# A change to a kernel

A Trainium2 kernel in raw Bass. Each change is traced through the code before it is run; then its result is given, and at the end why.

## The inputs

From the reference program:

~~~python
kernel_name = 'mk_adaln_ffn_d2_seqx_r8_ae1ce8'
~~~

The reference program's inputs, by name, type and shape:

~~~text
x: float32 [64, 32, 512]
cond_128: float32 [64, 128]
fside_S_0: float32 [32]
L0_cond_W0: float32 [128, 128]
L0_cond_b0: float32 [128]
L0_cond_W1: float32 [128, 128]
L0_cond_b1: float32 [128]
L0_cond_W2: float32 [128, 8]
L0_cond_b2: float32 [8]
L0_cond_weight: float32 [8, 32, 32, 1]
L0_cond_bias_k: float32 [8, 32]
L0_ffn_gate_q: int32 [1376, 512]
L0_ffn_gate_scale: float32 [1376]
L0_ffn_gate_A: float32 [512, 32]
L0_ffn_gate_B: float32 [32, 1376]
L0_ffn_up_q: int32 [1376, 512]
L0_ffn_up_scale: float32 [1376]
L0_ffn_up_A: float32 [512, 32]
L0_ffn_up_B: float32 [32, 1376]
L0_ffn_down_q: int32 [512, 1376]
L0_ffn_down_scale: float32 [512]
L0_ffn_down_A: float32 [1376, 32]
L0_ffn_down_B: float32 [32, 512]
L1_cond_weight: float32 [32, 8, 9]
L1_cond_c_weight: float32 [32, 128]
L1_ffn_weight: float32 [512, 512]
~~~

## The kernel

This version passes the check below. Parts that the changes do not touch are left out, as marked.

~~~python
from contextlib import ExitStack
import concourse.bass as bass
from concourse import mybir
F32 = mybir.dt.float32
F32R = mybir.dt.float32r
BF16 = mybir.dt.bfloat16
I32 = mybir.dt.int32
ACT = mybir.ActivationFunctionType
ALU = mybir.AluOpType
AX_X = mybir.AxisListType.X
P = 128
B, S, H = 64, 32, 512
TOKENS = B * S
I = 1376
R = 32
EXPERTS = 8
TAPS, PAD = 9, 4
CONV_GROUPS = 4
Q_ZERO, Q_STEP, LR_SCALE = 7.5, 0.005, 0.02
FP8_MAX, AMAX_MIN = 448.0, 1e-12
HC = H // P
IC = -(-I // P)
GROUPS = TOKENS // P
GB = P // S
TILE = 512
TILES = TOKENS // TILE
TG = TILE // P
PHASES = H // P
SHIFTS = 3
Q = 2 * GB
CG = S // CONV_GROUPS
STEPS = (1,) + (2,) * (GROUPS // 2 - 1) + (1,)
RING = 8
XT = 4
CONV_AFTER = (3, 3, 2, 8)
CONV_FROM = tuple(sum(CONV_AFTER[:j]) for j in range(TG))
XMAX, WMAX = PHASES * GROUPS, PHASES * GROUPS + 2
W_SPREAD = 5
W_STEPS = 4
ROUND_SCALE, ROUND_MIN = 2.0 ** 20, 1.5 * 2.0 ** 14
COND_WIDTHS = (B, P, P, EXPERTS, 1, 1, EXPERTS)
COND_AT = tuple(sum(COND_WIDTHS[:n]) for n in range(len(COND_WIDTHS)))
COND_COLS = sum(COND_WIDTHS)
OB = P // S
def width(ic):
    return min(P, I - ic * P)
def build(nc, x, cond_pack, cond_w, bias_k, gate_q, up_q, gate_s, up_s,
          lr_a, gate_b, up_b, down_q, down_s, down_a, down_b, conv_w, ctx_w, fside, ffn_w,
          batch_mask, ident_in, sel_in, turned, out):
    with ExitStack() as ctx:
        def sb(name, shape, dt, stack=ctx):
            return stack.enter_context(nc.sbuf_tensor(name, shape, dt))
        def sem(name):
            return ctx.enter_context(nc.semaphore(name))
        ps = ctx.enter_context(nc.psum_tensor("ps", [P, 8, 512], F32))
        x_nat = sb("x_nat", [P, GROUPS, H], F32)
# ... lines 57 to 61 left out
        ident = sb("ident", [P, P], F32)
        ones = sb("ones", [P, P], F32)
        y_buf = sb("y_buf", [P, 2, H], F32)
# ... lines 65 to 68 left out
        down_w = sb("down_w", [P, IC, H], F32R)
        gate_b4 = sb("gate_b4", [P, I], F32R)
        up_b4 = sb("up_b4", [P, I], F32R)
        down_b4 = sb("down_b4", [P, H], F32R)
        lr_a_w = sb("lr_a_w", [P, HC, 2, 2, R], F32R)
        down_a_w = sb("down_a_w", [P, IC, 2, R], F32R)
        down_sb = sb("down_sb", [P, H], F32)
        agg_b = sb("agg_b", [P, TOKENS], F32)
        mix = sb("mix", [P, GROUPS, P], F32)
        a_buf = sb("a_buf", [P, 2, TILE], F32)
        b_buf = sb("b_buf", [P, 2, TILE], F32)
        sel = sb("sel", [P, 2, P], F32R)
        gate_sc = sb("gate_sc", [P, IC], F32)
        up_sc = sb("up_sc", [P, IC], F32)
        t_part = sb("t_part", [P, 2, R], F32)
        t_rep = sb("t_rep", [P, 2, 4, R], F32)
        t4d = sb("t4d", [P, 2, P], F32R)
        phase1 = ExitStack()
        gate_w = sb("gate_w", [P, HC * I], F32R, phase1)
        up_w = sb("up_w", [P, HC * I], F32R, phase1)
        h_hi = sb("h_hi", [P, IC, TILE], F32R, phase1)
        h_lo = sb("h_lo", [P, IC, TILE], F32R, phase1)
        phase1.close()
# ... lines 92 to 177 left out
        q_mm, l_mm = sem("q_mm"), sem("l_mm")
        ag_ready, au_ready = sem("ag_ready"), sem("au_ready")
        g_ready, u_ready = sem("g_ready"), sem("u_ready")
        silu_ready, h_ready = sem("silu_ready"), sem("h_ready")
        h_hi_ready, h_lo_ready = sem("h_hi_ready"), sem("h_lo_ready")
        down_mm = sem("down_mm")
        part_ready, rep_ready, rep_tr = sem("part_ready"), sem("rep_ready"), sem("rep_tr")
        t4d_hi_ready, t4d_lo_ready = sem("t4d_hi_ready"), sem("t4d_lo_ready")
        down_l_mm = sem("down_l_mm")
        yq_ready, y_ready, x2_ready = sem("yq_ready"), sem("y_ready"), sem("x2_ready")
        stage_hi_ready, stage_lo_ready = sem("stage_hi_ready"), sem("stage_lo_ready")
        stored = sem("stored")
        xt_in = [sem(f"xt_in{n}") for n in range(XT)]
# ... lines 191 to 206 left out
        def slot_width(n):
            kind, ic = slots[n]
            return H if kind == "down" else HC * width(ic)
        def slot(n):
            return x_nat[:, GROUPS - RING + n % RING, 0:slot_width(n)].bitcast(I32)
        def slot_dram(n):
            kind, ic = slots[n]
            a = {"gate": gate_q, "up": up_q, "down": down_q}[kind]
            return a[:, H * ic:H * ic + slot_width(n)]
        def slot_weights(n):
            kind, ic = slots[n]
            w = {"gate": gate_w[:], "up": up_w[:], "down": down_w[:].rearrange("p c n -> p (c n)")}[kind]
            return w[:, H * ic:H * ic + slot_width(n)]
        def bank(ic, n):
            return 4 * (ic % 2) + n
# ... lines 222 to 225 left out
        def by_chunk(ap, k):
            return ap[:, 0:k * H].rearrange("p (c q) -> p c q", c=HC)
        def conv_out(g, part):
            banks = ps[:, 2 * (g % 2):2 * (g % 2) + 2, :].rearrange("p k (b m n) -> p (k b) m n", b=2, m=2)
            return banks[:, :, part, :]
        def plain(ap):
            return ap.bitcast(F32)
        def x_tile(dram, t):
            return dram[t * TILE:(t + 1) * TILE, :].rearrange("(g p) h -> p g h", p=P)
        def spread_mix(copy, q, args):
            for b in range(GB):
                src = ps[q * S:(q + 1) * S, 5, :].rearrange("p (o g b) -> p b g o", g=GROUPS, b=GB)[:, b]
                dst = mix[b * S:(b + 1) * S, :, b * S:(b + 1) * S].rearrange("p g (o q) -> p q g o", q=OB)[:, q]
                last = copy(dst, src, *args)
            return last
        block = ctx.enter_context(nc.Block())
        @block.sync
        def _(sp):
# ... lines 244 to 252 left out
            def load_slot(n):
                if n >= RING:
                    sp.wait_ge(q_ready, n - RING + 1)
                sp.dma_start(slot(n), slot_dram(n)).then_inc(q_in[n % RING], 16)
# ... lines 257 to 277 left out
            def store(g):
                sp.wait_ge(stage_hi_ready, g + 1)
                sp.wait_ge(stage_lo_ready, g + 1)
                sp.dma_start(turned[g].rearrange("m p h -> p m h"), plain(stage[:])).then_inc(stored, 16)
            def load(g):
                sp.wait_ge(stored, 16 * (g + 1))
                if g < XT:
                    sp.wait_ge(q_mm, 2 * TILES * IC)
                    sp.wait_ge(xt_zero, XT)
                else:
                    sp.wait_ge(conv_mm, g - XT + 1)
                sp.dma_start(plain(xt[g % XT][:, :, 1:P + 1]),
                             turned[g].rearrange("m (b c) (k n) -> (c k) (m b) n", b=GB, n=P)).then_inc(xt_in[g % XT], 16)
            for g in range((TILES - 1) * TG):
                if g == (TILES - 1) * TG - 1:
                    sp.wait_ge(cond_mm, TILES * HC)
                    sp.dma_start(ffn_f, ffn_w).then_inc(ffn_in, 16)
                store(g)
            for g in range(XT):
                load(g)
            for j in range(TG):
                for g in range(CONV_FROM[j] + XT, min(CONV_FROM[j] + CONV_AFTER[j] + XT, GROUPS)):
                    if j == TG - 1 and g == GROUPS - 2:
                        store(GROUPS - 1)
                    load(g)
                if j < TG - 1:
                    store((TILES - 1) * TG + j)
            for n, (g, k) in enumerate(steps):
                sp.wait_ge(o_ready, n + 1)
# ... lines 307 to 311 left out
        def _(pe):
            mm = nc.tensor.matmul
            pe.wait_ge(cond_in, 16)
            mm(ps[:, 0, 0:B], w0_sb, cond_sb, start=True, stop=True).then_inc(h0_mm, 1)
            pe.wait_ge(h0_act, 1)
            mm(ps[:, 1, 0:B], w1_sb, h0[:], start=True, stop=True).then_inc(h1_mm, 1)
# ... lines 318 to 324 left out
            for o in range(S // OB):
                last = mm(ps[:, 5, o * B:(o + 1) * B], cond_w_sb[:, o, :], att_t[:], start=True, stop=True)
            last.then_inc(mix_mm, 1)
            def mixed_bias(t):
                mm(ps[:, 4 + t, :], ones[0:EXPERTS, :],
                   att_bias[:].rearrange("k b s -> k (b s)")[:, t * TILE:(t + 1) * TILE],
                   start=True, stop=True).then_inc(aggb_mm, 1)
            pe.wait_ge(const_set, 1)
            pe.wait_ge(att_ready, 2)
            mixed_bias(0)
            def condition(t):
                pe.wait_ge(x_in[t], 16)
                for c in range(HC):
                    for g in range(t * TG, (t + 1) * TG):
                        last = mm(ps[:, c, (g % TG) * P:(g % TG + 1) * P], x_nat[:, g, c * P:(c + 1) * P],
                                  mix[:, g, :], start=True, stop=True)
                    last.then_inc(cond_mm, 1)
                    yield
            def down_low_rank_turn(t, j):
                n = t * TG + j
                pe.wait_ge(rep_ready, n + 1)
                nc.tensor.transpose(ps[:, 6 + j % 2, P:2 * P], t_rep[:, j % 2].rearrange("p m r -> p (m r)"),
                                    ident[:]).then_inc(rep_tr, 1)
            def down_low_rank(t, j):
                n = t * TG + j
                pe.wait_ge(t4d_hi_ready, n + 1)
                pe.wait_ge(t4d_lo_ready, n + 1)
                mm(ps[:, 6 + j % 2, :], t4d[:, j % 2, :], down_b4[:], start=True, stop=True).then_inc(down_l_mm, 1)
            def down(t, j):
                if j == 0:
                    pe.wait_ge(u_ready, t * IC + IC - 1)
                    if t == 0:
                        pe.wait_ge(down_ready, 1)
                if j >= 2:
                    pe.wait_ge(y_ready, t * TG + j - 1)
                for ic in range(IC):
                    k = width(ic)
                    if j == 0:
                        pe.wait_ge(h_lo_ready, t * IC + ic + 1)
                        if t == 0:
                            pe.wait_ge(q_ready, 2 * IC + ic + 1)
                    if j > 0 and ic == 3:
                        down_low_rank_turn(t, j - 1)
                    if j > 0 and ic == 8:
                        down_low_rank(t, j - 1)
                    for part in (h_hi, h_lo):
                        lhs = part[0:k, ic, j * P:(j + 1) * P]
                        first, end = ic == 0 and part is h_hi, ic == IC - 1 and part is h_lo
                        mm(ps[:, 4 + j % 2, :], lhs, down_w[0:k, ic, :], start=first, stop=end)
                        last = mm(ps[:, 6 + j % 2, 0:2 * R], lhs,
                                  down_a_w[0:k, ic].rearrange("p m r -> p (m r)"), start=first, stop=end)
                last.then_inc(down_mm, 1)
            def quantised(t, ic, m):
                if t == 0:
                    pe.wait_ge(q_ready, 2 * ic + m + 1)
                w = (gate_w, up_w)[m]
                k = width(ic)
                for c in range(HC):
                    for part in (x1_hi, x1_lo):
                        last = mm(ps[0:k, bank(ic, 2 * m), :], w[:, H * ic + c * k:H * ic + (c + 1) * k],
                                  part[:, c, :], start=c == 0 and part is x1_hi, stop=c == HC - 1 and part is x1_lo)
                last.then_inc(q_mm, 1)
            def low_rank(t, ic, m):
                w = (gate_b4, up_b4)[m]
                mm(ps[0:width(ic), bank(ic, 2 * m + 1), :], w[:, ic * P:ic * P + width(ic)], t4[m],
                   start=True, stop=True).then_inc(l_mm, 1)
            def spread(diagonal, to, mm_sem):
                pe.wait_ge(diagonal, 1)
                mm(ps[:, to, 0:P], ones[:], diag[:], start=True, stop=True).then_inc(mm_sem, 1)
            def convolve(g, tail):
                pe.wait_ge(xt_in[g % XT], 16 * (g // XT + 1))
                if g == 0:
                    pe.wait_ge(conv_ready, 1)
                    pe.wait_ge(ctx_ready, 2)
                    pe.wait_ge(u_ready, TILES * IC)
                if g >= 2:
                    pe.wait_ge(z_ready, g - 1)
                for b in range(GB):
                    if b == GB // 2 and tail == 1:
                        down_low_rank_turn(TILES - 1, TG - 1)
                    if b == GB // 2 and tail == 2:
                        down_low_rank(TILES - 1, TG - 1)
                    to = ps[:, 2 * (g % 2) + b // 2, :]
                    if b % 2 == 0:
                        mm(to.rearrange("p (q f o) -> p q f o", q=4, f=PHASES),
                           ctx_pick[:, g:g + 1].to_broadcast([B, P]),
                           ctx_rhs[:, b:b + 2].rearrange("b q m o -> b (q m) o").unsqueeze(2)
                           .to_broadcast([B, 4, PHASES, S]), start=True, stop=False)
                    for k in range(SHIFTS):
                        for m in range(2):
                            last = mm(to[:, b % 2 * 2 * P:(b % 2 + 1) * 2 * P], xt[g % XT][:, m * GB + b, k:k + P],
                                      conv_wt[:, k].rearrange("p m n -> p (m n)"), start=False,
                                      stop=b % 2 == 1 and m == 1 and k == SHIFTS - 1)
                last.then_inc(conv_mm, 1)
            pe.wait_ge(mix_ready, 2)
            for _ in condition(0):
# ... lines 421 to 425 left out
            pe.wait_ge(aggb_ready, 1)
            mm(ps[0:B, 4, 0:S], cond_sb, stage_ctx_w[:], start=True, stop=True).then_inc(ctx_mm, 1)
            pe.wait_ge(aggb_ready, TILES)
            pe.wait_ge(ctx_sum, 1)
            for t in range(TILES):
# ... lines 431 to 434 left out
                for c in range(HC):
                    for part in (x1_hi, x1_lo):
                        last = mm(ps[:, bank(0, 1), :], lr_a_w[:, c].rearrange("p m v r -> p (m v r)"),
                                  part[:, c, :], start=c == 0 and part is x1_hi,
                                  stop=c == HC - 1 and part is x1_lo)
                last.then_inc(p_mm, 1)
                if t > 0:
                    down_low_rank_turn(t - 1, TG - 1)
                quantised(t, 0, 0)
                if t > 0:
                    down_low_rank(t - 1, TG - 1)
                quantised(t, 0, 1)
                pe.wait_ge(p_hi_ready, t + 1)
                pe.wait_ge(p_lo_ready, t + 1)
                if t > 0:
                    pe.wait_ge(y_ready, t * TG)
                for m in range(2):
                    mm(ps[:, bank(1, 2 * m + 1), :], sel[:, m, :], p_hi, start=True, stop=False)
                    mm(ps[:, bank(1, 2 * m + 1), :], sel[:, m, :], p_lo, start=False, stop=True).then_inc(sel_mm, 1)
                if t == 0:
                    pe.wait_ge(lrb_ready, 2)
# ... lines 456 to 471 left out
                for j in range(TG):
                    down(t, j)
                    if t + 1 < TILES and j == TG - 2:
                        for _ in condition(t + 1):
                            pass
                    if t == TILES - 1:
                        for n in range(CONV_AFTER[j]):
                            convolve(CONV_FROM[j] + n, j == TG - 1 and n)
            spread(x_diag, 6, x_row_mm)
            pe.wait_ge(wq_step, W_STEPS * HC)
            for n, (g, k) in enumerate(steps):
                pe.wait_ge(q_fp8_ready, n + 1)
                if n >= 2:
                    pe.wait_ge(o_ready, n - 1)
                for j in range(k):
                    for c in range(HC):
                        last = mm(ps[:, 2 * (n % 2) + j, :], by_chunk(q_fp8[:, n % 2], k)[:, c, j * P:(j + 1) * P],
                                  ffn_q[:, c * H:(c + 1) * H], start=c == 0, stop=c == HC - 1)
                last.then_inc(ffn_mm, 1)
        @block.scalar
        def _(act):
# ... lines 493 to 508 left out
            def split_mixed(t):
                for c in range(HC):
                    act.wait_ge(xs_ready, t * HC + c + 1)
                    activation(x1_hi[:, c, :], split_buf[c], copy).then_inc(x1_hi_ready, 1)
            def keep_bias(t):
                act.wait_ge(aggb_mm, t + 1)
                activation(agg_b[:, t * TILE:(t + 1) * TILE], ps[:, 4 + t, :], copy).then_inc(aggb_ready, 1)
            keep_bias(0)
            act.wait_ge(lrb_in, 2 * 16)
            activation(gate_b4[:], stage_gate_b[:], copy).then_inc(lrb_hi, 1)
            activation(up_b4[:], stage_up_b[:], copy).then_inc(lrb_hi, 1)
            split_mixed(0)
            for t in range(1, TILES):
                keep_bias(t)
            act.wait_ge(down_in, 3 * 16)
            activation(down_a_w[:, :, 0, :], stage_down_a[:], copy).then_inc(down_hi, 1)
            activation(down_b4[:], stage_down_b[:], copy).then_inc(down_hi, 1)
            act.wait_ge(conv_in, 4 * 16)
            activation(conv_wt[:, :, 0, :], stage_conv[:], copy).then_inc(conv_hi, 1)
            activation(ctx_pick[:], stage_mask[:, GB:], copy).then_inc(ctx_ready, 1)
            act.wait_ge(ctx_full, 1)
            activation(ctx_rhs[:, :, 0, :], y_buf[0:B, 1, 0:P].rearrange("b (q o) -> b q o", q=GB),
                       copy).then_inc(ctx_hi, 1)
            def down_part(t, j):
                act.wait_ge(down_mm, t * TG + j + 1)
                activation(t_part[:, j % 2, :], ps[:, 6 + j % 2, R:2 * R], copy,
                           scale=LR_SCALE).then_inc(part_ready, 1)
            def down_t4(t, j):
                act.wait_ge(rep_tr, t * TG + j + 1)
                activation(t4d[:, j % 2, :], ps[:, 6 + j % 2, P:2 * P], copy).then_inc(t4d_hi_ready, 1)
            def h_high(t, ic):
                n = t * IC + ic
                act.wait_ge(h_ready, n + 1)
                k = width(ic)
                activation(h_hi[0:k, ic, :], a_buf[0:k, ic % 2, :], copy).then_inc(h_hi_ready, 1)
            def stage_high(g):
                act.wait_ge(x2_ready, g + 1)
                if g > 0:
                    act.wait_ge(stored, 16 * g)
                activation(stage[:, 0, :], x_nat[:, g, :], copy).then_inc(stage_hi_ready, 1)
            def conv_low(g):
                act.wait_ge(conv_mm, g + 1)
                if g == 0:
                    act.wait_ge(h_ready, TILES * IC)
                if g >= 2:
                    act.wait_ge(z_ready, g - 1)
                activation(conv_part[:, g % 2, :].rearrange("p (b n) -> p b n", b=GB), conv_out(g, 1),
                           copy).then_inc(part_out, 1)
            for t in range(TILES):
                act.wait_ge(p_mm, t + 1)
                activation(p_hi, ps[:, bank(0, 1), :], copy, scale=LR_SCALE).then_inc(p_hi_ready, 1)
                if t > 0:
                    down_t4(t - 1, TG - 1)
                if t == 0:
                    act.wait_ge(scale_ready, 2)
                for ic in range(IC):
                    n = t * IC + ic
                    k = width(ic)
                    act.wait_ge(q_mm, 2 * n + 1)
                    if ic >= 2:
                        act.wait_ge(h_lo_ready, n - 1)
                    activation(a_buf[0:k, ic % 2, :], ps[0:k, bank(ic, 0), :], copy,
                               scale=gate_sc[0:k, ic:ic + 1]).then_inc(ag_ready, 1)
                    act.wait_ge(q_mm, 2 * n + 2)
                    activation(b_buf[0:k, ic % 2, :], ps[0:k, bank(ic, 2), :], copy,
                               scale=up_sc[0:k, ic:ic + 1]).then_inc(au_ready, 1)
                    if ic == 0:
                        for m in range(2):
                            act.wait_ge(sel_mm, 2 * t + m + 1)
                            activation(t4[m], ps[:, bank(1, 2 * m + 1), :], copy).then_inc(t4_hi_ready, 1)
                    if ic >= 1:
                        h_high(t, ic - 1)
# ... lines 581 to 584 left out
                    if t == TILES - 1 and 5 <= ic < 5 + HC:
                        c = ic - 5
                        if c == 0:
                            act.wait_ge(w_steps, 5)
                        else:
                            act.wait_ge(wq_step, (c - 1) * W_STEPS + 1)
                        activation(w_abs16, ffn_f[:, c * H:(c + 1) * H], ACT.Abs,
                                   scale=small[:, 19:20]).then_inc(w_abs, 1)
                h_high(t, IC - 1)
                for j in range(TG):
                    down_part(t, j)
                    if j > 0:
                        stage_high(t * TG + j - 1)
                    if j == 2 and t + 1 < TILES:
                        split_mixed(t + 1)
                    if t == TILES - 1:
                        for n in range(CONV_AFTER[j] if j < TG - 1 else 1):
                            conv_low(CONV_FROM[j] + n)
                    if j < TG - 1 or t == TILES - 1:
                        down_t4(t, j)
            conv_low(CONV_FROM[-1] + 1)
            stage_high(GROUPS - 1)
            for g in range(CONV_FROM[-1] + 2, GROUPS):
                conv_low(g)
            act.wait_ge(x_scale_ready, 1)
            for n, (g, k) in enumerate(steps):
                if n >= 2:
                    act.wait_ge(m_ready, n - 1)
                activation(by_chunk(v16[:, n % 2], k), t_t[:, :, g * P:(g + k) * P], ACT.Abs,
                           scale=small[:, 15:16]).then_inc(v_ready, 1)
        @block.gpsimd
        def _(pool):
            nc.gpsimd.memset(mix[:], 0.0).then_inc(mix_zero, 1)
            for m, (w, st) in enumerate(((gate_b4, stage_gate_b), (up_b4, stage_up_b))):
                pool.wait_ge(lrb_hi, m + 1)
                for q in (1, 3):
                    rows = slice(q * S, (q + 1) * S)
                    last = nc.gpsimd.tensor_tensor(w[rows, :], st[rows, :], plain(w[rows, :]), ALU.subtract)
                last.then_inc(lrb_ready, 1)
            def stage_low(g):
                pool.wait_ge(stage_hi_ready, g + 1)
                nc.gpsimd.tensor_tensor(stage[:, 1, :], x_nat[:, g, :], plain(stage[:, 0, :]),
                                        ALU.subtract).then_inc(stage_lo_ready, 1)
            for t in range(TILES):
                for ic in range(IC):
                    n = t * IC + ic
                    k = width(ic)
                    pool.wait_ge(h_hi_ready, n + 1)
                    nc.gpsimd.tensor_tensor(h_lo[0:k, ic, :], a_buf[0:k, ic % 2, :], plain(h_hi[0:k, ic, :]),
                                            ALU.subtract).then_inc(h_lo_ready, 1)
                    if ic == 1 and t > 0:
                        n = t * TG - 1
                        pool.wait_ge(y_ready, n + 1)
                        nc.gpsimd.tensor_tensor(x_nat[:, n, :], y_buf[:, n % 2, :], x_nat[:, n, :],
                                                ALU.add).then_inc(x2_ready, 1)
                    if ic == 3 and t > 0:
                        stage_low(t * TG - 1)
                for j in range(TG - 1):
                    n = t * TG + j
                    pool.wait_ge(y_ready, n + 1)
                    nc.gpsimd.tensor_tensor(x_nat[:, n, :], y_buf[:, j % 2, :], x_nat[:, n, :],
                                            ALU.add).then_inc(x2_ready, 1)
                    stage_low(n)
            for n, (g, k) in enumerate(steps):
                if k == 1:
                    continue
                pool.wait_ge(v_plus_ready, n + 1)
                if n >= 2:
                    pool.wait_ge(q_fp8_ready, n - 1)
                nc.gpsimd.tensor_tensor(q_raw[:, n % 2, 0:k * H], v_plus[:, n % 2, 0:k * H], m16[:, n % 2, 0:k * H],
                                        ALU.subtract).then_inc(q_raw_ready, 1)
        @block.vector
        def _(dve):
# ... lines 658 to 660 left out
            dve.wait_ge(logit_mm, 1)
            v.tensor_tensor(logits[:], ps[0:B, 2, 0:EXPERTS], b2_sb, ALU.add).then_inc(soft, 1)
            dve.wait_ge(soft, 1)
            v.tensor_reduce(stat[:, 0:1], logits[:], AX_X, ALU.max, negate=True).then_inc(soft, 1)
# ... lines 665 to 672 left out
            def expert_bias(b0, b1):
                v.tensor_tensor(att_bias[:, b0:b1], att_t[:, b0:b1].unsqueeze(2).to_broadcast([EXPERTS, b1 - b0, S]),
                                bias_k_sb[:].unsqueeze(1).to_broadcast([EXPERTS, b1 - b0, S]),
                                ALU.mult).then_inc(att_ready, 1)
# ... lines 677 to 683 left out
            def convert(n):
                dve.wait_ge(q_in[n % RING], 16 * (n // RING + 1))
                v.tensor_scalar(slot_weights(n), slot(n), Q_ZERO, None, ALU.subtract).then_inc(q_ready, 1)
            def split_mixed(t):
                for c in range(HC):
                    dve.wait_ge(cond_mm, t * HC + c + 1)
                    v.tensor_tensor(split_buf[c], ps[:, c, :], agg_b[:, t * TILE:(t + 1) * TILE],
                                    ALU.add).then_inc(xs_ready, 1)
                    if c > 0:
                        split_low(t, c - 1)
                split_low(t, HC - 1)
            def split_low(t, c):
                dve.wait_ge(x1_hi_ready, t * HC + c + 1)
                v.tensor_tensor(x1_lo[:, c, :], split_buf[c], plain(x1_hi[:, c, :]),
                                ALU.subtract).then_inc(x1_lo_ready, 1)
# ... lines 699 to 712 left out
            v.tensor_tensor(y_buf[0:B, 1, 0:P].rearrange("p (b o) -> p b o", b=GB),
                            y_buf[0:B, 0, 0:S].unsqueeze(1).to_broadcast([B, GB, S]),
                            stage_mask[:, 0:GB].unsqueeze(2).to_broadcast([B, GB, S]), ALU.mult).then_inc(ctx_full, 1)
            convert(2)
            convert(3)
# ... lines 718 to 722 left out
            dve.wait_ge(down_in, 3 * 16)
            v.tensor_scalar(down_sb[:], down_sb[:], Q_STEP, None, ALU.mult).then_inc(down_ready, 1)
            dve.wait_ge(conv_hi, 1)
            v.tensor_tensor(conv_wt[:, :, 1, :], stage_conv[:], plain(conv_wt[:, :, 0, :]),
                            ALU.subtract).then_inc(conv_ready, 1)
            dve.wait_ge(ctx_hi, 1)
            v.tensor_tensor(ctx_rhs[:, :, 1, :], y_buf[0:B, 1, 0:P].rearrange("b (q o) -> b q o", q=GB),
                            plain(ctx_rhs[:, :, 0, :]), ALU.subtract).then_inc(ctx_ready, 1)
            def down_rep(t, j):
                n = t * TG + j
                dve.wait_ge(part_ready, n + 1)
                v.scalar_tensor_tensor(t_rep[:, j % 2], ps[:, 6 + j % 2, 0:R].unsqueeze(1).to_broadcast([P, 4, R]),
                                       LR_SCALE, t_part[:, j % 2].unsqueeze(1).to_broadcast([P, 4, R]),
                                       ALU.mult, ALU.add).then_inc(rep_ready, 1)
            def down_scaled(t, j):
                n = t * TG + j
                if n >= 2:
                    dve.wait_ge(x2_ready, n - 1)
                v.tensor_tensor(y_buf[:, j % 2, :], ps[:, 4 + j % 2, :], down_sb[:], ALU.mult).then_inc(yq_ready, 1)
            def down_t4(t, j):
                dve.wait_ge(t4d_hi_ready, t * TG + j + 1)
                v.tensor_tensor(t4d[64:P, j % 2, :], ps[64:P, 6 + j % 2, P:2 * P], plain(t4d[64:P, j % 2, :]),
                                ALU.subtract).then_inc(t4d_lo_ready, 1)
            def down_sum(t, j):
                n = t * TG + j
                dve.wait_ge(down_l_mm, n + 1)
                dve.wait_ge(yq_ready, n + 1)
                v.tensor_tensor(y_buf[:, j % 2, :], ps[:, 6 + j % 2, :], y_buf[:, j % 2, :],
                                ALU.add).then_inc(y_ready, 1)
            def diagonal(col, largest, done):
                dve.wait_ge(largest, 1)
                v.tensor_scalar(diag[:], ident[:], amax[:, col:col + 1], None, ALU.mult).then_inc(done, 1)
            def scale_from(row_mm, at, to, steps_done):
                largest, inverse = small[:, to:to + 1], small[:, to + 1:to + 2]
                dve.wait_ge(row_mm, 1)
                v.tensor_reduce(largest, ps[:, at, 0:P], AX_X, ALU.max).then_inc(steps_done, 1)
                dve.wait_ge(steps_done, 1)
                v.tensor_scalar(largest, largest, AMAX_MIN, None, ALU.max).then_inc(steps_done, 1)
                dve.wait_ge(steps_done, 2)
                v.reciprocal(inverse, largest).then_inc(steps_done, 1)
                dve.wait_ge(steps_done, 3)
            def weight_max(c):
                dve.wait_ge(ffn_in, 16)
                v.tensor_reduce(amax[:, WMAX + c:WMAX + c + 1], ffn_f[:, c * H:(c + 1) * H], AX_X, ALU.max,
                                apply_absolute_value=True).then_inc(wmax_part, 1)
            def weight_largest():
                dve.wait_ge(wmax_part, HC)
                v.tensor_reduce(amax[:, XMAX + 1:XMAX + 2], amax[:, WMAX:WMAX + HC], AX_X, ALU.max).then_inc(wmax, 1)
                diagonal(XMAX + 1, wmax, w_diag)
            def weight_scale():
                scale_from(w_row_mm, bank(W_SPREAD, 1), 4, w_steps)
                v.tensor_scalar(small[:, 18:19], small[:, 5:6], FP8_MAX, None, ALU.mult).then_inc(w_steps, 1)
                v.tensor_scalar(small[:, 19:20], small[:, 5:6], FP8_MAX, ROUND_SCALE, ALU.mult,
                                ALU.mult).then_inc(w_steps, 1)
                dve.wait_ge(w_steps, 5)
            def round_weight(n):
                c = n // W_STEPS
                w, scale = ffn_f[:, c * H:(c + 1) * H], small[:, 18:19]
                if n > 0:
                    dve.wait_ge(wq_step, n)
                if n % W_STEPS == 0:
                    dve.wait_ge(w_abs, c + 1)
                (lambda: v.tensor_scalar(w_m16, w_abs16, ROUND_MIN, None, ALU.max),
                 lambda: v.scalar_tensor_tensor(w_plus, w, scale, w_m16, ALU.mult, ALU.add),
                 lambda: v.tensor_tensor(w_m16, w_plus, w_m16, ALU.subtract),
                 lambda: v.tensor_scalar(ffn_q[:, c * H:(c + 1) * H], w_m16, FP8_MAX, -FP8_MAX, ALU.min,
                                         ALU.max))[n % W_STEPS]().then_inc(wq_step, 1)
            def conv_sum(g):
                dve.wait_ge(part_out, g + 1)
                if g == 0:
                    dve.wait_ge(q_mm, 2 * TILES * IC)
                v.tensor_tensor(t_t[:, :, g * P:(g + 1) * P].rearrange("p f (b o) -> p b f o", b=GB),
                                conv_out(g, 0).rearrange("p b (f o) -> p b f o", f=PHASES),
                                conv_part[:, g % 2, :].rearrange("p (b f o) -> p b f o", b=GB, f=PHASES),
                                ALU.add).then_inc(z_ready, 1)
                dve.wait_ge(z_ready, g + 1)
                v.tensor_reduce(amax[:, PHASES * g:PHASES * (g + 1)], t_t[:, :, g * P:(g + 1) * P], AX_X, ALU.max,
                                apply_absolute_value=True).then_inc(amax_ready, 1)
            for t in range(TILES):
                if t > 0:
                    down_t4(t - 1, TG - 1)
                dve.wait_ge(p_hi_ready, t + 1)
                v.scalar_tensor_tensor(p_lo, ps[:, bank(0, 1), :], LR_SCALE, plain(p_hi), ALU.mult,
                                       ALU.subtract).then_inc(p_lo_ready, 1)
                if t > 0:
                    down_sum(t - 1, TG - 1)
                for m in range(2):
                    dve.wait_ge(t4_hi_ready, 2 * t + m + 1)
                    v.tensor_tensor(t4[m][64:P], ps[64:P, bank(1, 2 * m + 1), :], plain(t4[m][64:P]),
                                    ALU.subtract).then_inc(t4_lo_ready, 1)
                for ic in range(IC):
                    n = t * IC + ic
# ... lines 815 to 844 left out
                if t == TILES - 1:
                    dve.wait_ge(q_mm, 2 * TILES * IC)
                    for n in range(XT):
                        for at in (0, P + 1):
                            last = v.memset(plain(xt[n][:, :, at:at + 1]), 0.0)
                        last.then_inc(xt_zero, 1)
                for j in range(TG):
                    down_rep(t, j)
                    down_scaled(t, j)
                    if j == 2 and t + 1 < TILES:
                        split_mixed(t + 1)
                    if t == TILES - 1:
                        for n in range(CONV_AFTER[j] if j < TG - 1 else 1):
                            conv_sum(CONV_FROM[j] + n)
                    if j < TG - 1 or t == TILES - 1:
                        down_t4(t, j)
                        down_sum(t, j)
            n = GROUPS - 1
            dve.wait_ge(y_ready, n + 1)
            v.tensor_tensor(x_nat[:, n, :], y_buf[:, n % 2, :], x_nat[:, n, :], ALU.add).then_inc(x2_ready, 1)
            dve.wait_ge(stage_hi_ready, n + 1)
            v.tensor_tensor(stage[:, 1, :], x_nat[:, n, :], plain(stage[:, 0, :]),
                            ALU.subtract).then_inc(stage_lo_ready, 1)
            for g in range(CONV_FROM[-1] + 1, GROUPS):
                conv_sum(g)
            dve.wait_ge(amax_ready, GROUPS)
            v.tensor_reduce(amax[:, XMAX:XMAX + 1], amax[:, 0:XMAX], AX_X, ALU.max).then_inc(xmax, 1)
            diagonal(XMAX, xmax, x_diag)
            scale_from(x_row_mm, 6, 6, x_steps)
            v.tensor_scalar(small[:, 15:16], small[:, 7:8], FP8_MAX, ROUND_SCALE, ALU.mult,
                            ALU.mult).then_inc(x_scale_ready, 1)
            v.tensor_scalar(small[:, 16:17], small[:, 7:8], FP8_MAX, None, ALU.mult).then_inc(x_scale_ready, 1)
            v.tensor_scalar(small[:, 17:18], small[:, 6:7], 1.0 / FP8_MAX, None, ALU.mult).then_inc(x_scale_ready, 1)
            dve.wait_ge(x_scale_ready, 3)
            v.tensor_scalar(small[:, 17:18], small[:, 17:18], small[:, 4:5], 1.0 / FP8_MAX, ALU.mult,
                            ALU.mult).then_inc(x_scale_ready, 1)
            def subtract(n, k):
                dve.wait_ge(v_plus_ready, n + 1)
                v.tensor_tensor(q_raw[:, n % 2, 0:k * H], v_plus[:, n % 2, 0:k * H], m16[:, n % 2, 0:k * H],
                                ALU.subtract).then_inc(q_own_ready, 1)
            def wait_subtracted(n):
                own = steps[n][1] == 1
                dve.wait_ge(q_own_ready if own else q_raw_ready,
                            sum((k == 1) == own for _, k in steps[:n + 1]))
            def clip(n, k):
                wait_subtracted(n)
                if n >= 2:
                    dve.wait_ge(ffn_mm, n - 1)
                v.tensor_scalar(q_fp8[:, n % 2, 0:k * H], q_raw[:, n % 2, 0:k * H], FP8_MAX, -FP8_MAX,
                                ALU.min, ALU.max).then_inc(q_fp8_ready, 1)
            def output(n, g, k):
                if n == 0:
                    dve.wait_ge(x_scale_ready, 4)
                dve.wait_ge(ffn_mm, n + 1)
                if n >= 2:
                    dve.wait_ge(out_done[n % 2], 16 * (n // 2))
                banks = ps[:, 2 * (n % 2):2 * (n % 2) + k, :].rearrange("p k h -> p (k h)")
                v.scalar_tensor_tensor(o_buf[:, n % 2, 0:k * H], banks, small[:, 17:18],
                                       x_nat[:, g:g + k, :].rearrange("p k h -> p (k h)"),
                                       ALU.mult, ALU.add).then_inc(o_ready, 1)
# ... lines 905 to 925 left out
def kernel(x, cond_128, fside_S_0, L0_cond_W0, L0_cond_b0, L0_cond_W1, L0_cond_b1, L0_cond_W2, L0_cond_b2,
# ... lines 927 to 934 left out
    def chunked(w):
        w = a(w).T[order].reshape(HC, P, I)
        return np.concatenate([w[:, :, ic * P:ic * P + width(ic)].transpose(1, 0, 2).reshape(P, -1)
                               for ic in range(IC)], axis=1)
    def by_chunk(w):
        w = a(w)
        w = np.concatenate([w, np.zeros((IC * P - I,) + w.shape[1:], w.dtype)])
        return w.reshape(IC, P, -1).transpose(1, 0, 2).reshape(P, -1)
    def broadcast(w, n):
        return np.broadcast_to(a(w)[None, :], (n, len(w)))
# ... lines 945 to 963 left out
    sel = ((row % R == col % R) & (row // (2 * R) == col // P)).astype(np.float32)
    arrays = {
# ... lines 966 to 969 left out
        "lr_a": lr_a.reshape(P, -1), "gate_b": np.tile(a(L0_ffn_gate_B), (4, 1)),
        "up_b": np.tile(a(L0_ffn_up_B), (4, 1)),
        "down_q": by_chunk(a(L0_ffn_down_q)[order].T), "down_s": broadcast(a(L0_ffn_down_scale)[order], P),
        "down_a": by_chunk(L0_ffn_down_A), "down_b": np.tile(a(L0_ffn_down_B)[:, order], (4, 1)),
# ... lines 974 to 980 left out
    aps = [nc.dram_tensor(k, v.shape, mybir.dt.from_np(v.dtype), kind="ExternalInput").ap()
           for k, v in arrays.items()]
    out = nc.dram_tensor("out", (TOKENS, H), F32, kind="ExternalOutput").ap()
    turned = nc.dram_tensor("turned", (GROUPS, 2, P, H), F32, kind="Internal").ap()
# ... lines 985 to 990 left out
~~~

## The check

Each version is built for the chip and then run in the instruction-level simulator with its race detector on. The run must end, and the outputs must be finite and agree with the reference within bounds. A version can fail by a data race, a semaphore race, a deadlock, NaN or inf, wrong values, a read of memory that it has not written, or a refusal by the build. The simulator fills memory that was never written with NaN and refuses most reads of bytes that still belong to an earlier tile.

## Change 1, to the kernel above

~~~diff
--- before.py
+++ after.py
@@ -80,9 +80,9 @@
         sel = sb("sel", [P, 2, P], F32R)
         gate_sc = sb("gate_sc", [P, IC], F32)
         up_sc = sb("up_sc", [P, IC], F32)
-        t_part = sb("t_part", [P, 2, R], F32)
-        t_rep = sb("t_rep", [P, 2, 4, R], F32)
-        t4d = sb("t4d", [P, 2, P], F32R)
+        pd_hi = sb("pd_hi", [2 * R, TILE], F32R)
+        pd_lo = sb("pd_lo", [2 * R, TILE], F32R)
+        t4d = sb("t4d", [P, TILE], F32R)
         phase1 = ExitStack()
         gate_w = sb("gate_w", [P, HC * I], F32R, phase1)
         up_w = sb("up_w", [P, HC * I], F32R, phase1)
@@ -181,7 +181,8 @@
         silu_ready, h_ready = sem("silu_ready"), sem("h_ready")
         h_hi_ready, h_lo_ready = sem("h_hi_ready"), sem("h_lo_ready")
         down_mm = sem("down_mm")
-        part_ready, rep_ready, rep_tr = sem("part_ready"), sem("rep_ready"), sem("rep_tr")
+        pd_mm, pd_hi_ready, pd_lo_ready = sem("pd_mm"), sem("pd_hi_ready"), sem("pd_lo_ready")
+        seld_mm = sem("seld_mm")
         t4d_hi_ready, t4d_lo_ready = sem("t4d_hi_ready"), sem("t4d_lo_ready")
         down_l_mm = sem("down_l_mm")
         yq_ready, y_ready, x2_ready = sem("yq_ready"), sem("y_ready"), sem("x2_ready")
@@ -297,7 +298,7 @@
                 load(g)
             for j in range(TG):
                 for g in range(CONV_FROM[j] + XT, min(CONV_FROM[j] + CONV_AFTER[j] + XT, GROUPS)):
-                    if j == TG - 1 and g == GROUPS - 2:
+                    if j == TG - 1 and g == GROUPS - 3:
                         store(GROUPS - 1)
                     load(g)
                 if j < TG - 1:
@@ -340,16 +341,17 @@
                                   mix[:, g, :], start=True, stop=True)
                     last.then_inc(cond_mm, 1)
                     yield
-            def down_low_rank_turn(t, j):
-                n = t * TG + j
-                pe.wait_ge(rep_ready, n + 1)
-                nc.tensor.transpose(ps[:, 6 + j % 2, P:2 * P], t_rep[:, j % 2].rearrange("p m r -> p (m r)"),
-                                    ident[:]).then_inc(rep_tr, 1)
+            def down_repeat(t):
+                pe.wait_ge(pd_hi_ready, t + 1)
+                pe.wait_ge(pd_lo_ready, t + 1)
+                mm(ps[:, 7, :], sel[0:2 * R, 0, :], pd_hi[:], start=True, stop=False)
+                mm(ps[:, 7, :], sel[0:2 * R, 0, :], pd_lo[:], start=False, stop=True).then_inc(seld_mm, 1)
             def down_low_rank(t, j):
-                n = t * TG + j
-                pe.wait_ge(t4d_hi_ready, n + 1)
-                pe.wait_ge(t4d_lo_ready, n + 1)
-                mm(ps[:, 6 + j % 2, :], t4d[:, j % 2, :], down_b4[:], start=True, stop=True).then_inc(down_l_mm, 1)
+                if j == 0:
+                    pe.wait_ge(t4d_hi_ready, t + 1)
+                    pe.wait_ge(t4d_lo_ready, t + 1)
+                mm(ps[:, 6 + j % 2, :], t4d[:, j * P:(j + 1) * P], down_b4[:],
+                   start=True, stop=True).then_inc(down_l_mm, 1)
             def down(t, j):
                 if j == 0:
                     pe.wait_ge(u_ready, t * IC + IC - 1)
@@ -363,17 +365,22 @@
                         pe.wait_ge(h_lo_ready, t * IC + ic + 1)
                         if t == 0:
                             pe.wait_ge(q_ready, 2 * IC + ic + 1)
-                    if j > 0 and ic == 3:
-                        down_low_rank_turn(t, j - 1)
-                    if j > 0 and ic == 8:
-                        down_low_rank(t, j - 1)
+                    if j == 1 and ic == 3:
+                        down_repeat(t)
+                    if j == 1 and ic == 8:
+                        down_low_rank(t, 0)
                     for part in (h_hi, h_lo):
-                        lhs = part[0:k, ic, j * P:(j + 1) * P]
                         first, end = ic == 0 and part is h_hi, ic == IC - 1 and part is h_lo
-                        mm(ps[:, 4 + j % 2, :], lhs, down_w[0:k, ic, :], start=first, stop=end)
-                        last = mm(ps[:, 6 + j % 2, 0:2 * R], lhs,
-                                  down_a_w[0:k, ic].rearrange("p m r -> p (m r)"), start=first, stop=end)
+                        if j == 0:
+                            low = mm(ps[0:2 * R, 6, :], down_a_w[0:k, ic].rearrange("p m r -> p (m r)"),
+                                     part[0:k, ic, :], start=first, stop=end)
+                        last = mm(ps[:, 4 + j % 2, :], part[0:k, ic, j * P:(j + 1) * P], down_w[0:k, ic, :],
+                                  start=first, stop=end)
+                if j == 0:
+                    low.then_inc(pd_mm, 1)
                 last.then_inc(down_mm, 1)
+                if j > 0:
+                    down_low_rank(t, j)
             def quantised(t, ic, m):
                 if t == 0:
                     pe.wait_ge(q_ready, 2 * ic + m + 1)
@@ -391,7 +398,7 @@
             def spread(diagonal, to, mm_sem):
                 pe.wait_ge(diagonal, 1)
                 mm(ps[:, to, 0:P], ones[:], diag[:], start=True, stop=True).then_inc(mm_sem, 1)
-            def convolve(g, tail):
+            def convolve(g):
                 pe.wait_ge(xt_in[g % XT], 16 * (g // XT + 1))
                 if g == 0:
                     pe.wait_ge(conv_ready, 1)
@@ -400,10 +407,6 @@
                 if g >= 2:
                     pe.wait_ge(z_ready, g - 1)
                 for b in range(GB):
-                    if b == GB // 2 and tail == 1:
-                        down_low_rank_turn(TILES - 1, TG - 1)
-                    if b == GB // 2 and tail == 2:
-                        down_low_rank(TILES - 1, TG - 1)
                     to = ps[:, 2 * (g % 2) + b // 2, :]
                     if b % 2 == 0:
                         mm(to.rearrange("p (q f o) -> p q f o", q=4, f=PHASES),
@@ -438,11 +441,7 @@
                                   part[:, c, :], start=c == 0 and part is x1_hi,
                                   stop=c == HC - 1 and part is x1_lo)
                 last.then_inc(p_mm, 1)
-                if t > 0:
-                    down_low_rank_turn(t - 1, TG - 1)
                 quantised(t, 0, 0)
-                if t > 0:
-                    down_low_rank(t - 1, TG - 1)
                 quantised(t, 0, 1)
                 pe.wait_ge(p_hi_ready, t + 1)
                 pe.wait_ge(p_lo_ready, t + 1)
@@ -476,7 +475,7 @@
                             pass
                     if t == TILES - 1:
                         for n in range(CONV_AFTER[j]):
-                            convolve(CONV_FROM[j] + n, j == TG - 1 and n)
+                            convolve(CONV_FROM[j] + n)
             spread(x_diag, 6, x_row_mm)
             pe.wait_ge(wq_step, W_STEPS * HC)
             for n, (g, k) in enumerate(steps):
@@ -529,13 +528,13 @@
             act.wait_ge(ctx_full, 1)
             activation(ctx_rhs[:, :, 0, :], y_buf[0:B, 1, 0:P].rearrange("b (q o) -> b q o", q=GB),
                        copy).then_inc(ctx_hi, 1)
-            def down_part(t, j):
-                act.wait_ge(down_mm, t * TG + j + 1)
-                activation(t_part[:, j % 2, :], ps[:, 6 + j % 2, R:2 * R], copy,
-                           scale=LR_SCALE).then_inc(part_ready, 1)
-            def down_t4(t, j):
-                act.wait_ge(rep_tr, t * TG + j + 1)
-                activation(t4d[:, j % 2, :], ps[:, 6 + j % 2, P:2 * P], copy).then_inc(t4d_hi_ready, 1)
+            def down_high(t):
+                act.wait_ge(pd_mm, t + 1)
+                activation(pd_hi[:], ps[0:2 * R, 6, :], copy, scale=LR_SCALE).then_inc(pd_hi_ready, 1)
+                yield
+                act.wait_ge(seld_mm, t + 1)
+                activation(t4d[:], ps[:, 7, :], copy).then_inc(t4d_hi_ready, 1)
+                yield
             def h_high(t, ic):
                 n = t * IC + ic
                 act.wait_ge(h_ready, n + 1)
@@ -557,8 +556,6 @@
             for t in range(TILES):
                 act.wait_ge(p_mm, t + 1)
                 activation(p_hi, ps[:, bank(0, 1), :], copy, scale=LR_SCALE).then_inc(p_hi_ready, 1)
-                if t > 0:
-                    down_t4(t - 1, TG - 1)
                 if t == 0:
                     act.wait_ge(scale_ready, 2)
                 for ic in range(IC):
@@ -591,21 +588,22 @@
                         activation(w_abs16, ffn_f[:, c * H:(c + 1) * H], ACT.Abs,
                                    scale=small[:, 19:20]).then_inc(w_abs, 1)
                 h_high(t, IC - 1)
+                high = down_high(t)
+                next(high)
                 for j in range(TG):
-                    down_part(t, j)
-                    if j > 0:
-                        stage_high(t * TG + j - 1)
-                    if j == 2 and t + 1 < TILES:
+                    last_tile = t == TILES - 1
+                    if j == 2 and not last_tile:
                         split_mixed(t + 1)
-                    if t == TILES - 1:
-                        for n in range(CONV_AFTER[j] if j < TG - 1 else 1):
+                    if last_tile and j < TG - 1:
+                        for n in range(CONV_AFTER[j] if j == 0 else 1):
                             conv_low(CONV_FROM[j] + n)
-                    if j < TG - 1 or t == TILES - 1:
-                        down_t4(t, j)
-            conv_low(CONV_FROM[-1] + 1)
-            stage_high(GROUPS - 1)
-            for g in range(CONV_FROM[-1] + 2, GROUPS):
-                conv_low(g)
+                    if j == 0:
+                        next(high)
+                    if j < TG - 1 or last_tile:
+                        stage_high(t * TG + j)
+                    if last_tile and j > 0:
+                        for g in range(CONV_FROM[j] + (j < TG - 1), CONV_FROM[j] + CONV_AFTER[j]):
+                            conv_low(g)
             act.wait_ge(x_scale_ready, 1)
             for n, (g, k) in enumerate(steps):
                 if n >= 2:
@@ -632,19 +630,15 @@
                     pool.wait_ge(h_hi_ready, n + 1)
                     nc.gpsimd.tensor_tensor(h_lo[0:k, ic, :], a_buf[0:k, ic % 2, :], plain(h_hi[0:k, ic, :]),
                                             ALU.subtract).then_inc(h_lo_ready, 1)
-                    if ic == 1 and t > 0:
-                        n = t * TG - 1
-                        pool.wait_ge(y_ready, n + 1)
-                        nc.gpsimd.tensor_tensor(x_nat[:, n, :], y_buf[:, n % 2, :], x_nat[:, n, :],
-                                                ALU.add).then_inc(x2_ready, 1)
                     if ic == 3 and t > 0:
                         stage_low(t * TG - 1)
-                for j in range(TG - 1):
+                for j in range(TG if t + 1 < TILES else TG - 1):
                     n = t * TG + j
                     pool.wait_ge(y_ready, n + 1)
                     nc.gpsimd.tensor_tensor(x_nat[:, n, :], y_buf[:, j % 2, :], x_nat[:, n, :],
                                             ALU.add).then_inc(x2_ready, 1)
-                    stage_low(n)
+                    if j < TG - 1:
+                        stage_low(n)
             for n, (g, k) in enumerate(steps):
                 if k == 1:
                     continue
@@ -728,21 +722,19 @@
             dve.wait_ge(ctx_hi, 1)
             v.tensor_tensor(ctx_rhs[:, :, 1, :], y_buf[0:B, 1, 0:P].rearrange("b (q o) -> b q o", q=GB),
                             plain(ctx_rhs[:, :, 0, :]), ALU.subtract).then_inc(ctx_ready, 1)
-            def down_rep(t, j):
-                n = t * TG + j
-                dve.wait_ge(part_ready, n + 1)
-                v.scalar_tensor_tensor(t_rep[:, j % 2], ps[:, 6 + j % 2, 0:R].unsqueeze(1).to_broadcast([P, 4, R]),
-                                       LR_SCALE, t_part[:, j % 2].unsqueeze(1).to_broadcast([P, 4, R]),
-                                       ALU.mult, ALU.add).then_inc(rep_ready, 1)
             def down_scaled(t, j):
                 n = t * TG + j
                 if n >= 2:
                     dve.wait_ge(x2_ready, n - 1)
                 v.tensor_tensor(y_buf[:, j % 2, :], ps[:, 4 + j % 2, :], down_sb[:], ALU.mult).then_inc(yq_ready, 1)
-            def down_t4(t, j):
-                dve.wait_ge(t4d_hi_ready, t * TG + j + 1)
-                v.tensor_tensor(t4d[64:P, j % 2, :], ps[64:P, 6 + j % 2, P:2 * P], plain(t4d[64:P, j % 2, :]),
-                                ALU.subtract).then_inc(t4d_lo_ready, 1)
+            def down_parts_low(t):
+                dve.wait_ge(pd_hi_ready, t + 1)
+                v.scalar_tensor_tensor(pd_lo[:], ps[0:2 * R, 6, :], LR_SCALE, plain(pd_hi[:]), ALU.mult,
+                                       ALU.subtract).then_inc(pd_lo_ready, 1)
+            def down_low(t):
+                dve.wait_ge(t4d_hi_ready, t + 1)
+                v.tensor_tensor(t4d[64:P, :], ps[64:P, 7, :], plain(t4d[64:P, :]), ALU.subtract).then_inc(
+                    t4d_lo_ready, 1)
             def down_sum(t, j):
                 n = t * TG + j
                 dve.wait_ge(down_l_mm, n + 1)
@@ -799,13 +791,9 @@
                 v.tensor_reduce(amax[:, PHASES * g:PHASES * (g + 1)], t_t[:, :, g * P:(g + 1) * P], AX_X, ALU.max,
                                 apply_absolute_value=True).then_inc(amax_ready, 1)
             for t in range(TILES):
-                if t > 0:
-                    down_t4(t - 1, TG - 1)
                 dve.wait_ge(p_hi_ready, t + 1)
                 v.scalar_tensor_tensor(p_lo, ps[:, bank(0, 1), :], LR_SCALE, plain(p_hi), ALU.mult,
                                        ALU.subtract).then_inc(p_lo_ready, 1)
-                if t > 0:
-                    down_sum(t - 1, TG - 1)
                 for m in range(2):
                     dve.wait_ge(t4_hi_ready, 2 * t + m + 1)
                     v.tensor_tensor(t4[m][64:P], ps[64:P, bank(1, 2 * m + 1), :], plain(t4[m][64:P]),
@@ -848,24 +836,27 @@
                         for at in (0, P + 1):
                             last = v.memset(plain(xt[n][:, :, at:at + 1]), 0.0)
                         last.then_inc(xt_zero, 1)
+                down_parts_low(t)
                 for j in range(TG):
-                    down_rep(t, j)
                     down_scaled(t, j)
+                    if j == 0:
+                        if t == TILES - 1:
+                            for n in range(CONV_AFTER[0]):
+                                conv_sum(n)
+                        down_low(t)
+                    down_sum(t, j)
                     if j == 2 and t + 1 < TILES:
                         split_mixed(t + 1)
-                    if t == TILES - 1:
-                        for n in range(CONV_AFTER[j] if j < TG - 1 else 1):
+                    if t == TILES - 1 and 0 < j < TG - 1:
+                        for n in range(CONV_AFTER[j]):
                             conv_sum(CONV_FROM[j] + n)
-                    if j < TG - 1 or t == TILES - 1:
-                        down_t4(t, j)
-                        down_sum(t, j)
             n = GROUPS - 1
             dve.wait_ge(y_ready, n + 1)
             v.tensor_tensor(x_nat[:, n, :], y_buf[:, n % 2, :], x_nat[:, n, :], ALU.add).then_inc(x2_ready, 1)
             dve.wait_ge(stage_hi_ready, n + 1)
             v.tensor_tensor(stage[:, 1, :], x_nat[:, n, :], plain(stage[:, 0, :]),
                             ALU.subtract).then_inc(stage_lo_ready, 1)
-            for g in range(CONV_FROM[-1] + 1, GROUPS):
+            for g in range(CONV_FROM[-1], GROUPS):
                 conv_sum(g)
             dve.wait_ge(amax_ready, GROUPS)
             v.tensor_reduce(amax[:, XMAX:XMAX + 1], amax[:, 0:XMAX], AX_X, ALU.max).then_inc(xmax, 1)
~~~

### Trace

1. The diff in order.
- Buffers: `t_part`, `t_rep` and the two-slot `t4d` go; `pd_hi`, `pd_lo` [64, 512] and `t4d` [128, 512] come, all F32R.
- Semaphores: `part_ready`, `rep_ready`, `rep_tr` go; `pd_mm`, `pd_hi_ready`, `pd_lo_ready`, `seld_mm` come. `down_mm` stays declared.
- sync: `store(GROUPS - 1)` moves from before `load(14)` to before `load(13)`.
- PE: the per-group transpose becomes `down_repeat(t)` into bank 7; the low-rank parts go once per tile into `ps[0:64, 6, :]` during j = 0; `down_low_rank` for j ≥ 1 follows its own `down`.
- PE: `convolve` loses `tail`, and the head of the next tile loses its low-rank work.
- scalar: `down_part` and `down_t4` give way to the generator `down_high`; the tile loop is reordered.
- gpsimd: group 3 of a tile is added in the j loop.
- vector: `down_rep` and `down_t4` give way to `down_parts_low` and `down_low`; `down_sum` moves; `conv_sum` order changes.

2. New operands. TILE = 512, R = 32, TG = 4, TILES = 4, IC = 11. `mm(ps[0:2 * R, 6, :], down_a_w[...] (64 columns), part[0:k, ic, :])` yields 64 partitions by 512 fp32, exactly one bank. `sel[0:64, 0, :]` against `pd_hi` [64, 512] has K = 64 and M = 128. From the host line, row r < 64 has `row // (2*R) == 0`, so the first half of `sel` picks column % 32 == row % 32. The product sums the two R-halves and repeats them four times, matching the old `t_rep`. The shapes agree.

3. Does the `start=True` on bank 6 disturb another group? The bank 6 group covers quadrants 0 and 1; its neighbour writes bank 4. The Trainium skill's PSUM page limits the clearing to the output's own bank and quadrants, so the interleaving does no harm.

4. Hand-off of `pd`. PE: `low.then_inc(pd_mm, 1)`. ACT: `wait_ge(pd_mm, t + 1)`, reads bank 6, writes `pd_hi`. DVE: `wait_ge(pd_hi_ready, t + 1)`, reads bank 6, writes `pd_lo`. PE: `down_repeat` waits for both, writes bank 7, increments `seld_mm`. ACT copies bank 7 into `t4d`; DVE corrects rows 64 to 127 after `t4d_hi_ready`; PE waits for both at j = 0. Every bank 6 and bank 7 reader in this chain finishes before the next writer. For reuse at t + 1, ACT has already passed `seld_mm >= t + 1`, and DVE has passed `t4d_hi_ready`, so `pd_hi` and `pd_lo` are free.

5. Removed waits. The old chain was PE `last.then_inc(down_mm, 1)`, ACT `act.wait_ge(down_mm, t * TG + j + 1)`, ACT increments `part_ready`, DVE `dve.wait_ge(part_ready, n + 1)` in `down_rep`, then `down_scaled(t, j)` reading `ps[:, 4 + j % 2, :]`. Both waits are deleted with their functions. In the printed new code `down_mm` is incremented and never waited on. The question is what now orders `down_scaled` behind the accumulation in bank 4 or 5.

6. `down_scaled(t, j)` holds one wait: `if n >= 2: dve.wait_ge(x2_ready, n - 1)`. That protects `y_buf[:, j % 2]` from the residual add of group n - 2; it says nothing about group n's matmuls. The order must come from earlier DVE waits, if anywhere.

7. First trip, t = 0, j = 0. `down_parts_low(0)` waits `pd_hi_ready >= 1`, which stands on `pd_mm >= 1`. The increment sits on `low`, the matmul for ic = 10 with `h_lo`. Inside that same trip the code issues `low` first and then `last = mm(ps[:, 4 + j % 2, :], ...)`. So `pd_mm` covers bank 4 up to its 21st matmul, while the 22nd, with `stop=end` true, follows. The TensorE page states that matmuls complete in program order, so `low` covers what precedes it and not the one behind it. DVE's read of bank 4 is unordered with that last write; in time the ACT step would probably hide it, but no semaphore does.

8. Second trip, t = 0, j = 1. DVE runs `down_low(0)`, then `down_sum(0, 0)`, then `down_scaled(0, 1)`, which reads bank 5. `down_sum(0, 0)` waits `down_l_mm >= 1`. PE issues that increment at `if j == 1 and ic == 8: down_low_rank(t, 0)`, inside `down(0, 1)`, before the matmuls of ic = 8, 9 and 10. Six writes into bank 5 therefore follow the increment. n = 1, so the `x2_ready` wait is skipped. Nothing lies between `down_sum(0, 0)` and `down_scaled(0, 1)` at t = 0. DVE may read bank 5 while PE still accumulates there; here even the time margin is thin, one 512-column `tensor_tensor` against six matmuls.

9. Middle trip, t = 1, j = 2, n = 6. `down_sum(1, 1)` waits `down_l_mm >= 6`. That increment is emitted after `down(1, 1)` but ahead of `down(1, 2)`. `down_scaled(1, 2)` then waits `x2_ready >= 5`, met by group 4's residual add. PE's 22 matmuls into bank 4 for j = 2 may not have begun or may be half done. Bank 4 then holds the old group's sum or a partial one. For j = 3 the same holds with bank 5. So wrong numbers lie behind the race as well.

10. Could a hidden line supply the missing order? `down_scaled` and the DVE loop around it are printed whole in the diff, with no gap between the calls at t = 0. The omitted lines 815 to 844 come before `down_parts_low(t)`, and `down_mm` for groups 1 to 3 of tile t cannot be waited on there, because `down(t, 1)` itself needs `down_parts_low(t)`. No other printed path carries `down_mm`.

11. Remaining places. PE bank reuse: `down` at j ≥ 2 waits `y_ready >= t * TG + j - 1`, which covers banks 4 + j % 2 and 6 + j % 2; the next tile waits `y_ready >= t * TG` before bank 5 is taken. Those close.
Last tile: ACT runs `conv_low` 0 to 2, `t4d`, `stage_high(12)`; DVE runs `conv_sum` 0 to 2 before `down_low`; PE runs convolve 0 to 2 before `down(3, 1)`. The orders match. `load(12)` needs `conv_mm >= 9`, and `store(15)` needs only `down_sum(3, 3)` and DVE's tail, both reached ahead of convolve 10's `z_ready >= 9`. No cycle appears.
gpsimd: the add of group 3 moves before the next tile's `h_lo`, and DVE's `down_sum(t, 3)` does not need that work, so it too proceeds.

12. Weighing. The missing order exists on every schedule from tile 0: DVE reads bank 4 against one unfenced matmul, and bank 5 against six. The detector should report a PE write and a DVE read of the same PSUM bytes before any output comparison is made. Wrong values would rank second, as a consequence of the same gap. No build refusal or deadlock was found. The forecast is a data race on `ps` in `down_scaled`, caused by the loss of the only waits on `down_mm`.

Verdict before the run: it fails with a data race (chance of passing: 4 in 100).

### Result

The version failed with a data race.

~~~text
PsumBankConflict: PSUM bank conflict (core 0): DVE READ(ps) and the earlier PE WRITE(ps) both use PSUM bank 4, partitions 0-31, and nothing orders them: the earlier instruction is PE instruction #287 and engine DVE is only synchronized with PE instructions through #286.
Prior Instruction I-632 :  PE Matmult out=[dt.float32@ps_set+2048:[[4096, 128], [1, 512]]] in=[dt.float32r@down_w_set+5120:[[5632, 96], [1, 512]], dt.float32r@h_lo_set+5120:[[5632, 96], [1, 128]]] start_tensor_calc=False stop_tensor_calc=True tile_size=(128, 128) tile_position=(0, 0)  update:S[down_mm]++1
Current Instruction I-3446 : DVE TensorTensor out=[dt.float32@y_buf_set:[[1024, 128], [1, 512]]] in=[dt.float32@ps_set+2048:[[4096, 128], [1, 512]], dt.float32@down_sb_set:[[512, 128], [1, 512]]] op=AluOpType.mult  update:S[yq_ready]++1
~~~

## Trying a fix

Steps 5 to 7 already found this fault. PE #287 is the last `h_lo` matmul into `ps[:, 4, :]`, updating `down_mm`; #286 is `low`, updating `pd_mm`, where DVE's knowledge ends. `down_scaled` must wait for its group's `down_mm`; this also closes steps 8 and 9.

~~~diff
--- before.py
+++ after.py
@@ -725,4 +725,5 @@
             def down_scaled(t, j):
                 n = t * TG + j
+                dve.wait_ge(down_mm, n + 1)
                 if n >= 2:
                     dve.wait_ge(x2_ready, n - 1)
~~~

`down_mm` rises once per group on its last matmul, so `n + 1` covers every bank 4 or 5 write before the read. The risk is a cycle: `down(t, 1)` needs `down_parts_low` and `down_low`, both issued before `down_scaled(t, 1)`, and later groups need only earlier `down_sum` calls, so none appears. In the last tile, convolve 2 needs `conv_sum(0)`, which also comes earlier. A hidden fault in the reordered tail is the remaining doubt. Chance of passing: 90 in 100.

The patched version passed the check.

The run confirms that the added wait closes the reported race and that no deadlock shows; the patched version was not run on a chip. The patch cures the fault and gives up only the unordered early read. The forecast's "later groups need only earlier `down_sum` calls" is false: in tile 3, convolve 3 to 7 precede `down(3, 3)` and also need earlier `conv_sum` calls. The printed code shows no other place to mend.

## Why change 1 failed

The rule is in the Trainium skill's PSUM page: two engines must not access one bank × quadrant unordered. Before the change, `down_part`'s wait on `down_mm`, passed on through `part_ready`, protected the read in `down_scaled`.

A chip could be harmed: the page says that an overlap raises an error and corrupts reads. At later j, early reads could take partial or old sums; the first pair's overlap is less likely, given the intervening work.

The trace in hindsight. The forecast was right, by the real cause: step 5 found the lost chain and step 7 the exact pair. The recounts hold: 22 matmuls per group, six into bank 5 after `down_low_rank(t, 0)` at ic = 8, and `down_l_mm >= 6` in `down_sum(1, 1)` just before `down_scaled` at n = 6.

Steps 8 and 9 were not reported by a run of their own, but follow from printed code, and the patched version's wait covers them. Step 10 names omitted lines 815 to 844; the failing run shows that they supply no order for the first pair. Step 11's finding of no cycle agrees with the patched version's completed run. Its words that `store(15)` "needs only `down_sum(3, 3)` and DVE's tail" are false: `store` also waits for `stage_hi_ready`, so it needs ACT's `stage_high(15)`, which itself waits for `stored >= 16 * 15`, that is, for the earlier stores.

To carry over. When a reader of a PSUM bank loses a wait, its own or one passed on through another engine's semaphore, find which increment still covers the last matmul into that bank; an increment on the matmul issued just before it does not.
